# Top-8 value lookup, masked cross-attention and grouped expert feed-forward, with layer norms

A Trainium2 kernel in raw Bass, and a series of changes to it. Each change is traced through the code, then its result is given.

The main loop runs over `TURNS` and pipelines several batches at once: PE computes score, projection, similarity and value matmuls, the Scalar engine copies and exponentiates, the Vector engine selects the top eight, sums and normalises, and Pool gathers rows and clips exponentials. A second phase transposes the stored result, dispatches tokens to slots, and runs 32 quads of expert matrices through `expert_in`, `hidden`, `expert_out` and `expert_evac`. In that phase `hb` has four slots, `set2` has three PSUM areas, and the Scalar and Vector engines take the even and odd quads and units respectively. Every engine has its own instruction stream, and counted semaphores such as `ffn1_pe`, `ffn2_pe`, `clip_done` and `den_full` order writers and readers across engines.

## The inputs

The reference program's inputs, by name, type and shape:

~~~text
x: float32 [16, 256, 256]
ctx_1024: float32 [16, 256, 256]
mask_BxS2_bk1: bool [16, 256]
L0_attn_A: float32 [64, 64]
L0_attn_Bm: float32 [256, 64]
L0_attn_W_imp: float32 [256, 64]
L0_attn_W_router: float32 [64, 256]
L0_attn_compress: float32 [64, 256, 128]
L0_attn_K: float32 [8192, 128]
L0_attn_V: float32 [8192, 256]
L0_xattn_Wq: float32 [256, 1024]
L0_xattn_Wkv: float32 [256, 2048]
L0_xattn_Wo: float32 [1024, 256]
L0_xattn_bo: float32 [256]
L0_ffn_controller: float32 [256, 32, 4]
L0_ffn_f1: float32 [256, 32, 4, 32]
L0_ffn_bias: float32 [32, 4, 32]
L0_ffn_f2: float32 [32, 4, 32, 256]
~~~

## The kernel

This version passes the check below. Parts that the changes do not touch are left out, as marked.

~~~python
from contextlib import ExitStack
import numpy as np
import concourse.bass as bass
from concourse import mybir
F32 = mybir.dt.float32
F32R = mybir.dt.float32r
U32 = mybir.dt.uint32
U8 = mybir.dt.uint8
ALU = mybir.AluOpType
ACT = mybir.ActivationFunctionType
AX = mybir.AxisListType.X
P = 128
B, S, D = 16, 256, 256
KT = D // P
TT = S // P
SD = 64
NC = 64
R = 128
NK = 8192
TOPK = 8
STW = 1024
H, DH = 16, 64
INNER = H * DH
NP = H // 2
GT = 32
SLOTS = 128
F = 32
NG = B * S // GT
NT = B * S // P
NQ = SLOTS // 4
RAD = 16
EPS = 1e-5
K_SCALE = float(R) ** -0.5
A_SCALE = float(DH) ** -0.5
E_LO, E_HI = float(np.exp(np.float32(-5.0))), float(np.exp(np.float32(5.0)))
PRE_PE = {k: n + 1 for n, k in enumerate(("scan1", "scan2", "hproj", "imp_pe", "impT_pe", "nw_pe", "nws_pe"))}
PRE_DVE = {k: n + 1 for n, k in enumerate(("scan1_evac", "scan2_evac", "hm_evac", "imp_max", "imp_sm", "uw_done",
                                           "nw_evac", "nd_done"))}
CB = 512
CH = 2048
NCH = NK // CH
PER = CH // CB
SCORES = NK // CB
NEX = 6
U = 4
NX = 8
NF = 20
NI = 3
AHEAD = 12
# ... lines 50 to 65 left out
JOB = {key: n for n, key in enumerate(key for c in range(-3, B + 1) for key in turn_jobs(c))}
def build(nc, x, xT, ctxT, mcol, A, AT, BmT, WimpT, WrT, comp, KmT, V, Wq, Wk, Wv, Wo, bo, ctrl, f1, fb, f2,
          ident, tie, cidx, out):
    rsc = nc.dram_tensor("den_scratch", [4, P, S], F32, kind="Internal").ap()
    scd = nc.dram_tensor("shared_compress", [B * KT, P * R], F32, kind="Internal").ap()
    x2d = nc.dram_tensor("x2_scratch", [B * S, D], F32, kind="Internal").ap()
    with ExitStack() as ctx:
        names = {}
        def sem(name):
            if name not in names:
                names[name] = ctx.enter_context(nc.semaphore(name))
            return names[name]
        def sb(stack, name, shape, dt=F32):
            return stack.enter_context(nc.sbuf_tensor(name, shape, dt))
        def ps(name, cols):
            return ctx.enter_context(nc.psum_tensor(name, [P, cols], F32))
# ... lines 82 to 134 left out
        cf = sb(work, "cand_idx_f", [P, NCH * 8])
        v8 = sb(work, "top_val", [P, TT, TOPK])
        p8 = sb(work, "top_pos", [P, TOPK], U32)
        eq = sb(work, "pos_onehot", [P, TOPK, NCH * 8])
        i8 = sb(work, "top_idx", [P, TT, TOPK], U32)
        nb = sb(work, "neg_max", [P, TT])
        w8 = sb(work, "top_weight", [P, TT, TOPK])
        wsum = sb(work, "weight_sum", [P, TT, 2])
        vg = sb(work, "v_rows", [P, TOPK, D])
        acc = sb(work, "x_sum", [P, TT, D])
        st = sb(work, "ln_stats", [P, TT, 6])
        ag = sb(work, "ln_aggr", [P, TT, 2])
        ve = sb(work, "ln_var", [P, TT])
        rs = sb(work, "ln_rstd", [P, TT])
        st2 = sb(work, "ln2_stats", [P, TT, 6])
        ag2 = sb(work, "ln2_aggr", [P, TT, 2])
        ve2 = sb(work, "ln2_var", [P, TT])
        rs2 = sb(work, "ln2_rstd", [P, TT])
        x1 = [sb(work, f"x1_{i}", [P, TT, D]) for i in range(2)]
        x1h, x1l = sb(work, "x1T_hi", [P, KT, S], F32R), sb(work, "x1T_lo", [P, KT, S], F32R)
        ct = sb(work, "ctxT_in", [P, KT, S])
        cth, ctl = sb(work, "ctx_hi", [P, KT, S], F32R), sb(work, "ctx_lo", [P, KT, S], F32R)
        kt = sb(work, "kT", [P, NP, S])
        qt = sb(work, "qT_heads", [P, NP, S])
        vv = sb(work, "v", [P, KT, INNER])
        ex = [sb(work, f"exp{i}", [P, KT, S]) for i in range(NEX)]
        rden = eq[:, :, :].rearrange("p k n -> p (k n)")
        main.close()
        exl = ctx.enter_context(ExitStack())
        dtt = sb(exl, "dispatchedT", [P, KT, NG // 2, SLOTS, 2])
        pma = sb(exl, "permT_all", [P, B * S])
        ctr = sb(exl, "controller", [P, KT, SLOTS])
        tiet = sb(exl, "tie", [P, GT])
        fbt = sb(exl, "ffn_bias", [P, NQ])
        xb = [sb(exl, f"x2_tile{u}", [P, D]) for u in range(NX)]
        xbt = [sb(exl, f"x2T_pair{u}", [P, KT, 2, P]) for u in range(2)]
        lg = sb(exl, "logits", [P, 8, GT])
        mx = sb(exl, "logit_max", [P, 8])
# ... lines 173 to 195 left out
        def need(eng, name, v):
            if v > 0:
                eng.wait_ge(sem(name), v)
        def job_bank(key):
            return pp[JOB[key] % 2]
        def job_free(eng, key):
            need(eng, f"proj_free{JOB[key] % 2}", JOB[key] // 2)
        def job_full(eng, key):
            need(eng, f"proj_full{JOB[key] % 2}", JOB[key] // 2 + 1)
        def job_done(eng, key):
            need(eng, f"proj_free{JOB[key] % 2}", JOB[key] // 2 + 1)
        def full(key):
            return sem(f"proj_full{JOB[key] % 2}")
        def free(key):
            return sem(f"proj_free{JOB[key] % 2}")
        def score_block(c, e):
            n = 2 * SCORES * c + 3 * SCORES + AHEAD + e
            return n, n // (2 * SCORES), n // SCORES % TT, n % SCORES
        TURNS = range(-4, B + 1)
        def hidden_done(eng, q):
            need(eng, ("hidden_act", "hidden_dve")[q % 2], q // 2 + 1)
        def unit_done(eng, u):
            need(eng, ("ffn2_act", "ffn2_dve")[u % 2], u // 2 + 1)
        sc_bank = [sp_[0], sp_[1], scp[0][:, 0:512], scp[0][:, 512:1024]]
        STAGES = [(KmT, c, kh[:, c * STW:(c + 1) * STW], kl[:, c * STW:(c + 1) * STW]) for c in range(NK // STW)]
        STAGES += [(w, k, wh[:, n, k, :], wl[:, n, k, :]) for n, w in enumerate((Wq, Wk, Wv)) for k in range(KT)]
        NCS = P * R // 512
        @block.sync
        def _(sp):
            for dst, src in ((pw[:, 1, :], A), (tpw[0][:, :], AT), (bmt[:, :], BmT), (wit[:, :], WimpT),
                             (pw[:, 0, :], ident[0:SD, 0:SD]), (qw[:, 0, :], ident[0:SD, 0:SD]), (idn[:, :], ident)):
                sp.dma_start(dst, src).then_inc(sem("small_in"), 16)
            for q in range(4):
                n = B * S // 4
# ... lines 230 to 245 left out
            for c in TURNS:
# ... lines 247 to 250 left out
                if 0 <= p < B:
                    need(sp, "x2_done", p + 1)
                    sp.dma_start(x2_v[p], x1[p % 2][:, :, :]).then_inc(sem("x2_stored"), 16)
                if 0 <= a + 2 < B:
                    if a + 1 >= 0:
# ... lines 256 to 277 left out
            def quad_load(q):
                need(sp, "ffn2_pe", 2 * (q // 2) + 2 - NF)
                sp.dma_start(f1q[q % NF][:, :, :], f1[:, :, q * P:(q + 1) * P]).then_inc(sem(f"fq_in{q % NF}"), 16)
                sp.dma_start(f2q[q % NF][:, :], f2[q]).then_inc(sem(f"fq_in{q % NF}"), 16)
# ... lines 282 to 304 left out
            for u in range(U):
                sp.wait_ge(sem(f"out_stored{u}"), 16 * NT // U)
        @block.tensor
        def _(pe):
            def mm(o, l, r, start=True, stop=True):
                return nc.tensor.matmul(o, l, r, start=start, stop=stop, skip_group_check=True)
            def mm3(o, lh, ll, rh, rl, first, last):
                mm(o, lh, rh, start=first, stop=False)
                mm(o, lh, rl, start=False, stop=False)
                return mm(o, ll, rh, start=False, stop=last)
# ... lines 315 to 371 left out
            pe.wait_ge(sem("pre_dve"), PRE_DVE["nw_evac"])
            mm(pp[1][0:NC, 0:B], ones[:, :], nw[:, 0, :]).then_inc(sem("pre_pe"), 1)
            pe.wait_ge(sem("pre_dve"), PRE_DVE["nd_done"])
            for n in range(NCS):
# ... lines 376 to 385 left out
            def score(c, e):
                n, batch, tile, r = score_block(c, e)
                if not 0 <= batch < B:
                    return
                if tile == 0 and r == 0:
                    job_done(pe, ("q", batch, 0))
                need(pe, "score_evac", n - 2)
                kc, tc = slice(r * CB, (r + 1) * CB), slice(tile * P, (tile + 1) * P)
                hi, lo = qth[batch % 2][:, tc], qtl[batch % 2][:, tc]
                mm3(scb[n % 3], hi, lo, kh[:, kc], kl[:, kc], True, True).then_inc(sem("score_full"), 1)
            def project(key, weight, cols, rh, rl):
                job_free(pe, key)
                for o in range(2):
                    cs = slice(cols + o * P, cols + (o + 1) * P)
                    for k in range(KT):
                        last = mm3(job_bank(key)[:, o * S:(o + 1) * S], wh[:, weight, k, cs], wl[:, weight, k, cs],
                                   rh[:, k, :], rl[:, k, :], k == 0, k == KT - 1)
                last.then_inc(full(key), 1)
            def x1_transpose(batch, tile):
                need(pe, "x1_done", TT * batch + tile + 1)
                need(pe, "exp_done", H * batch + tile - 1)
                for k in range(KT):
                    last = nc.tensor.transpose(sp_[tile][:, k * P:(k + 1) * P],
                                               x1[batch % 2][:, tile, k * P:(k + 1) * P], idn[:, :])
                last.then_inc(sem("x1T_pe"), 1)
            def sims(c, p):
                if p == 0:
                    for j in range(4):
                        job_done(pe, ("K", c, j))
                        job_done(pe, ("Q", c, j))
                need(pe, "exp_done", H * c + 2 * p)
                for k in range(KT):
                    for o in range(2):
                        r = slice(64 * o, 64 * o + 64)
                        last = mm(sp_[o][:, k * S:(k + 1) * S], kt[r, p, k * P:(k + 1) * P], qt[r, p, :])
                last.then_inc(sem("sim_full"), 1)
            def values(c, p):
                key = ("PV", c, p)
                need(pe, "clip_done", H * c + 2 * p + 2)
                if p == 0:
                    for j in range(4):
                        job_done(pe, ("V", c, j))
                job_free(pe, key)
                for k in range(KT):
                    for o in range(2):
                        h = 2 * p + o
                        last = mm(job_bank(key)[64 * o:64 * o + 64, 0:S], vv[:, k, h * DH:(h + 1) * DH],
                                  ex[(H * c + h) % NEX][:, k, :], start=(k == 0), stop=(k == KT - 1))
                last.then_inc(full(key), 1)
                if p % 2 == 1:
                    j = p // 2
                    if j % 2 == 0:
                        need(pe, "rden_done", 2 * c + j // 2)
                    for k in range(KT):
                        for q in range(4):
                            last = mm(den[32 * q:32 * q + 32, :], sel[:, j % 2, :], ex[(H * c + 4 * j + q) % NEX][:, k, :],
                                      start=(j % 2 == 0 and k == 0), stop=(j % 2 == 1 and k == KT - 1))
                    last.then_inc(sem("den_full"), 1)
            for c in TURNS:
                m, a, p = c + 1, c + 2, c - 1
                cross, mid, prep, out = (0 <= b < B for b in (c, m, a + 1, p))
                if cross:
                    need(pe, "ctx_lo", c + 1)
                for j in range(4):
                    if cross:
                        project(("K", c, j), 1, 2 * j * P, cth, ctl)
                    score(c, j)
                for tile in range(TT):
                    if out:
                        key = ("WO", p, tile)
                        need(pe, "ot_done", 2 * (p + 1))
                        job_free(pe, key)
                        for n in range(NP):
                            last = mm(job_bank(key)[:, 0:D], qt[:, n, tile * P:(tile + 1) * P], wo[:, n, :],
                                      start=(n == 0), stop=(n == NP - 1))
                        last.then_inc(full(key), 1)
                    score(c, 4 + 2 * tile)
                    score(c, 5 + 2 * tile)
                if cross:
                    need(pe, "x1_lo", TT * (c + 1))
                for j in range(4):
                    if cross:
                        project(("Q", c, j), 0, 2 * j * P, x1h, x1l)
                    score(c, 8 + j)
# ... lines 470 to 501 left out
            def x2_transpose(j):
                need(pe, "x2T_evac", j - 1)
                for t in range(2):
                    n = 2 * j + t
                    need(pe, f"xb_in{n % NX}", 16 * (n // NX + 1))
                    for k in range(KT):
                        last = nc.tensor.transpose(sp_[j % 2][:, (2 * k + t) * P:(2 * k + t + 1) * P],
                                                   xb[n % NX][:, k * P:(k + 1) * P], idn[:, :])
                last.then_inc(sem("x2T_pe"), 1)
            def logit(j):
                need(pe, "ctr_in", 16)
                need(pe, "x2T_evac", j + 1)
                need(pe, "logits", j)
                for k in range(KT):
                    last = mm(pp[0][:, 0:2 * P], ctr[:, k, :], xbt[j % 2][:, k, :, :].rearrange("p t s -> p (t s)"),
                              k == 0, k == KT - 1)
                last.then_inc(sem("logit_pe"), 1)
            def perm_transpose(j):
                need(pe, "perm_done", j + 1)
                need(pe, "perm_evac", j)
                for t in range(2):
                    last = nc.tensor.transpose(pp[1][:, t * P:(t + 1) * P], pma[:, (2 * j + t) * P:(2 * j + t + 1) * P],
                                               idn[:, :])
                last.then_inc(sem("perm_pe"), 1)
            def dispatch(j):
                need(pe, "perm_evac", j + 1)
                need(pe, "disp_act", j)
                need(pe, "disp_dve", j)
                for t in range(2):
                    for k in range(KT):
                        c0 = (2 * t + k) * P
                        for g in range(4):
                            r = slice(GT * g, GT * (g + 1))
                            last = mm(bank4[:, g, c0:c0 + SLOTS], xb[(2 * j + t) % NX][r, k * P:(k + 1) * P],
                                      pt[j % 2][r, t, :])
                last.then_inc(sem("disp_pe"), 1)
            def expert_in(q):
                need(pe, f"fq_in{q % NF}", 32 * (q // NF + 1))
                if q >= 2:
                    hidden_done(pe, q - 2)
                for k in range(KT):
                    for s in range(4):
                        r = slice(F * s, F * (s + 1))
                        last = mm(pp[q % 2][r, 0:NG], f1q[q % NF][:, k, r], dtt[:, k, :, 4 * q + s, :], k == 0, k == KT - 1)
                last.then_inc(sem("ffn1_pe"), 1)
            def expert_out(u):
                j, h = u // 2, u % 2
                hidden_done(pe, 2 * j)
                hidden_done(pe, 2 * j + 1)
                if u >= 3:
                    unit_done(pe, u - 3)
                for i in range(2):
                    q = 2 * j + i
                    for k in range(KT):
                        for s in range(2):
                            r = slice(F * (2 * h + s), F * (2 * h + s + 1))
                            c0 = s * CB + (2 * i + k) * NG
                            last = mm(set2[u % 3][:, c0:c0 + NG], f2q[q % NF][r, k * P:(k + 1) * P], hb[q % 4][r, :])
                last.then_inc(sem("ffn2_pe"), 1)
            def inter_transpose(n):
                need(pe, "inter_evac", n - 2)
                for g in range(4):
                    for k in range(KT):
                        c0 = g * D + k * P
                        last = nc.tensor.transpose(set2[n % 3][:, c0:c0 + P], dtt[:, k, 2 * n + g // 2, :, g % 2], idn[:, :])
                last.then_inc(sem("inter_pe"), 1)
            def collect(n):
                need(pe, "inter_evac", n + 1)
                need(pe, "sum3", n - 1)
                for g in range(4):
                    t0 = n * P + GT * g
                    last = mm(pp[n % 2][GT * g:GT * (g + 1), 0:D], pma[:, t0:t0 + GT], it_[n % NI][:, g, :])
                last.then_inc(sem("comb_pe"), 1)
            pe.wait_ge(sem("x2_stored"), 16 * B)
# ... lines 576 to 579 left out
                    x2_transpose(j + 2)
                if 0 <= j + 1 < B:
                    logit(j + 1)
                if 0 <= j < B:
                    perm_transpose(j)
            pe.wait_ge(sem("disp_act"), B)
            pe.wait_ge(sem("disp_dve"), B)
            for j in range(-1, NQ // 2):
                if 2 * j + 3 < NQ:
                    expert_in(2 * j + 2)
                    expert_in(2 * j + 3)
                if j >= 0:
                    expert_out(2 * j)
                    expert_out(2 * j + 1)
            unit_done(pe, NQ - 2)
            unit_done(pe, NQ - 1)
            for n in range(-1, NT):
                if n + 1 < NT:
                    inter_transpose(n + 1)
                if n >= 0:
                    collect(n)
        @block.scalar
        def _(act):
            for n, (src, c, hi, lo) in enumerate(STAGES):
                if n >= 2:
                    act.wait_ge(sem("stage_split"), n - 1)
                    act.wait_ge(sem("stage_hi"), n - 1)
                act.dma_start(stg[n % 2][:, :], src[:, c * STW:(c + 1) * STW]).then_inc(sem(f"stage_in{n % 2}"), 16)
                if n >= 1:
                    m = n - 1
                    act.wait_ge(sem(f"stage_in{m % 2}"), 16 * (m // 2 + 1))
                    nc.scalar.copy(STAGES[m][2], stg[m % 2][:, :]).then_inc(sem("stage_hi"), 1)
            m = len(STAGES) - 1
            act.wait_ge(sem(f"stage_in{m % 2}"), 16 * (m // 2 + 1))
            nc.scalar.copy(STAGES[m][2], stg[m % 2][:, :]).then_inc(sem("stage_hi"), 1)
            for dst, src in ((wo[:, :, :], Wo), (bob[:, :], bo), (cix[:, :, :], cidx), (mcu[:, :, :], mcol)):
                act.dma_start(dst, src).then_inc(sem("main_const"), 16)
            for n in range(4):
                act.wait_ge(sem("router_sub"), n + 1)
# ... lines 619 to 623 left out
            for n in range(NCS):
                act.wait_ge(sem("comp_used"), n + 1)
                if n >= 4:
                    act.wait_ge(sem(f"sc_store{n % 4}"), 16 * (n // 4))
                nc.scalar.copy(scs[n % 4], sc_bank[n % 4][0:B * KT, :]).then_inc(sem("sc_evac"), 1)
            act.wait_ge(sem("stage_split"), len(STAGES))
            for n in range(4):
                act.wait_ge(sem(f"sc_store{n}"), 16 * NCS // 4)
            act.wait_ge(sem("main_ready"), 1)
            def weights8(batch, tile):
                need(act, "idx_done", TT * batch + tile + 1)
                nc.scalar.activation(w8[:, tile, :], v8[:, tile, :], ACT.Exp, bias=nb[:, tile:tile + 1], scale=K_SCALE,
                                     accum_out=wsum[:, tile, 0:1]).then_inc(sem("w8_exp"), 1)
            def score_out(c, e):
                n, batch, tile, r = score_block(c, e)
                if not 0 <= batch < B:
                    return
                need(act, "score_full", n + 1)
                if n % PER == 0:
                    need(act, "cand_done", n // PER - 1)
                i = n % PER
                nc.scalar.copy(srow[n // PER % 2][:, i * CB:(i + 1) * CB], scb[n % 3]).then_inc(sem("score_evac"), 1)
            def x1_hi(batch, tile):
                need(act, "x1T_pe", TT * batch + tile + 1)
                nc.scalar.copy(x1h[:, :, tile * P:(tile + 1) * P],
                               sp_[tile][:, 0:D].rearrange("p (k s) -> p k s", k=KT)).then_inc(sem("x1_hi"), 1)
            def heads_out(key, to):
                job_full(act, key)
                nc.scalar.copy(to, job_bank(key)[:, :]).then_inc(free(key), 1)
            for c in TURNS:
                m, a = c + 1, c + 2
# ... lines 655 to 668 left out
                if prep:
                    key = ("q", a + 1, 0)
                    job_full(act, key)
                    nc.scalar.copy(qth[(a + 1) % 2][:, :], job_bank(key)[:, 0:S]).then_inc(sem("q_hi"), 1)
                for n in range(NP):
                    if cross:
# ... lines 675 to 682 left out
                    if cross and n:
                        key = ("PV", c, n - 1)
                        job_full(act, key)
                        nc.scalar.copy(qt[:, n - 1, :], job_bank(key)[:, 0:S]).then_inc(free(key), 1)
                    if mid and n == 1:
                        need(act, "ct_in", 16 * (m + 1))
                        nc.scalar.copy(cth[:, :, :], ct[:, :, :]).then_inc(sem("ctx_hi"), 1)
                if cross:
                    key = ("PV", c, NP - 1)
                    job_full(act, key)
                    nc.scalar.copy(qt[:, NP - 1, :], job_bank(key)[:, 0:S]).then_inc(free(key), 1)
                for j in range(4):
                    if mid:
                        heads_out(("V", m, j), vv[:, j // 2, 512 * (j % 2):512 * (j % 2) + 512])
                    score_out(c, 28 + j)
                    if 0 <= a < B and j == 1:
                        weights8(a, 0)
                if mid:
                    x1_hi(m, 0)
                    x1_hi(m, 1)
            def x2T_out(j):
                need(act, "x2T_pe", j + 1)
                need(act, "logit_pe", j - 1)
                nc.scalar.copy(xbt[j % 2][:, :, :, :].rearrange("p k t s -> p (k t s)"), sp_[j % 2])\
                    .then_inc(sem("x2T_evac"), 1)
            def perm_out(j):
                need(act, "perm_pe", j + 1)
                need(act, "disp_pe", j - 1)
                nc.scalar.copy(pt[j % 2][:, :, :].rearrange("p t s -> p (t s)"), pp[1][:, 0:2 * P])\
                    .then_inc(sem("perm_evac"), 1)
            def disp_out(j):
                need(act, "disp_pe", j + 1)
                for t in range(2):
                    last = nc.scalar.copy(dtt[:, :, 4 * j + 2 * t + 0, :, :],
                                          bank4[:, 0:2, t * D:(t + 1) * D].rearrange("p g (k s) -> p k s g", k=KT))
                last.then_inc(sem("disp_act"), 1)
            def hidden(q):
                need(act, "ffn1_pe", q + 1)
                need(act, "ffn2_pe", 2 * (q // 2 - 1))
                nc.scalar.activation(hb[q % 4][:, :], pp[q % 2][:, 0:NG], ACT.Relu, bias=fbt[:, q:q + 1])\
                    .then_inc(sem("hidden_act"), 1)
            def expert_evac(u):
                need(act, "ffn2_pe", u + 1)
                src = set2[u % 3].rearrange("p (s i k n g) -> p i k n s g", s=2, i=2, k=KT, g=2)
                for i in range(2):
                    s0 = 4 * u + 4 * i
                    for k in range(KT):
                        last = nc.scalar.copy(dtt[:, k, :, s0:s0 + 2, :], src[:, i, k])
                last.then_inc(sem("ffn2_act"), 1)
            def inter_out(n):
                need(act, "inter_pe", n + 1)
                need(act, "comb_pe", n - NI + 1)
                for i in range(2):
                    last = nc.scalar.copy(it_[n % NI][:, 2 * i:2 * i + 2, :].rearrange("p g d -> p (g d)"),
                                          set2[n % 3][:, i * CB:(i + 1) * CB])
                last.then_inc(sem("inter_evac"), 1)
            act.wait_ge(sem("x2_stored"), 16 * B)
            for j in range(-2, B + 1):
                if j >= 1:
                    disp_out(j - 1)
# ... lines 743 to 747 left out
            for j in range(-1, NQ // 2):
                if 2 * j + 3 < NQ:
                    hidden(2 * j + 2)
                if j >= 0:
                    expert_evac(2 * j)
            for n in range(NT):
                inter_out(n)
        @block.vector
        def _(dve):
            def after(name, ins, n):
                ins.then_inc(sem(name), 1)
                dve.wait_ge(sem(name), n)
# ... lines 760 to 832 left out
            def own(ins):
                n_own[0] += 1
                ins.then_inc(sem("own"), 1)
                dve.wait_ge(sem("own"), n_own[0])
            def candidates(c, s):
                g = NCH * TT * c + 3 * NCH + AHEAD // PER + s
                batch, tile, i = g // (NCH * TT), g // NCH % TT, g % NCH
                if not 0 <= batch < B:
                    return
                cs = slice(8 * i, 8 * i + 8)
                need(dve, "score_evac", PER * (g + 1))
                own(nc.vector.max(cv[:, tile, cs], srow[g % 2][:, :]))
                nc.vector.max_index(ci[:, tile, cs], cv[:, tile, cs], srow[g % 2][:, :]).then_inc(sem("cand_done"), 1)
            def merge(batch, tile):
                need(dve, "cand_done", NCH * (TT * batch + tile + 1))
                need(dve, "rden_stored", 32 * (batch - 2 + tile))
                own(nc.vector.max(v8[:, tile, :], cv[:, tile, :]))
                nc.vector.tensor_scalar(nb[:, tile:tile + 1], v8[:, tile, 0:1], -K_SCALE, None, ALU.mult)
                own(nc.vector.max_index(p8[:, :], v8[:, tile, :], cv[:, tile, :]))
                nc.vector.tensor_tensor(cf[:, :], ci[:, tile, :], cix[:, 0, :], ALU.add)
                own(nc.vector.tensor_tensor(eq[:, :, :], cix[:, 1, :].unsqueeze(1).to_broadcast([P, TOPK, NCH * 8]),
                                            p8[:, :].unsqueeze(2).to_broadcast([P, TOPK, NCH * 8]), ALU.is_equal))
                own(nc.vector.tensor_tensor(eq[:, :, :], eq[:, :, :],
                                            cf[:, :].unsqueeze(1).to_broadcast([P, TOPK, NCH * 8]), ALU.mult))
                with nc.allow_low_precision(reason="one index below 2^24 and zeros: exact"):
                    nc.vector.tensor_reduce(i8[:, tile, :], eq[:, :, :], AX, ALU.add).then_inc(sem("idx_done"), 1)
            def value_sum(batch, tile, ks):
                if ks[0] == 0:
                    need(dve, "w8_exp", TT * batch + tile + 1)
                    own(nc.vector.reciprocal(wsum[:, tile, 1:2], wsum[:, tile, 0:1]))
                    own(nc.vector.tensor_scalar(w8[:, tile, :], w8[:, tile, :], wsum[:, tile, 1:2], None, ALU.mult))
                    need(dve, f"xn_in{tile}", 16 * (batch + 1))
                    need(dve, "vg_in", 16 * TOPK * (TT * batch + tile + 1))
                for k in ks:
                    own(nc.vector.scalar_tensor_tensor(acc[:, tile, :], vg[:, k, :], w8[:, tile, k:k + 1],
                                                       acc[:, tile, :], ALU.mult, ALU.add))
                if ks[-1] == TOPK - 1:
                    own(nc.vector.bn_stats(st[:, tile, :], acc[:, tile, :]))
                    own(nc.vector.bn_aggr(ag[:, tile, :], st[:, tile, :]))
                    nc.vector.tensor_scalar(ve[:, tile:tile + 1], ag[:, tile, 1:2], EPS, None, ALU.add)\
                        .then_inc(sem("sum_done"), 1)
            def value_norm(batch, tile):
                need(dve, "rstd1", TT * batch + tile + 1)
                need(dve, "x2_stored", 16 * (batch - 1))
                nc.vector.tensor_scalar(x1[batch % 2][:, tile, :], acc[:, tile, :], ag[:, tile, 0:1],
                                        rs[:, tile:tile + 1], ALU.subtract, ALU.mult).then_inc(sem("x1_done"), 1)
            def x1_lo(batch, tile):
                need(dve, "x1_hi", TT * batch + tile + 1)
                ts = slice(tile * P, (tile + 1) * P)
                nc.vector.tensor_tensor(x1l[:, :, ts], sp_[tile][:, 0:D].rearrange("p (k s) -> p k s", k=KT),
                                        x1h[:, :, ts].bitcast(F32), ALU.subtract).then_inc(sem("x1_lo"), 1)
            def den_inverse(c, h):
                n = 2 * c + h
                need(dve, "den_full", 2 * n + 2)
                need(dve, "rden_stored", 16 * n)
                need(dve, "idx_done", min(TT * (c + 2) + 1, TT * B))
                nc.vector.reciprocal(rden, den).then_inc(sem("rden_done"), 1)
            for c in TURNS:
                m, a, p = c + 1, c + 2, c - 1
                cross, mid, attn, prep, out = (0 <= b < B for b in (c, m, a, a + 1, p))
                if mid:
                    value_sum(m, 0, range(TOPK))
                candidates(c, 0)
                if mid:
                    merge(m, 1)
                if out:
                    z = x1[p % 2]
                    need(dve, "bo_done", p + 1)
                    for tile in range(TT):
                        key = ("WO", p, tile)
                        job_full(dve, key)
                        nc.vector.tensor_tensor(z[:, tile, :], job_bank(key)[:, 0:D], z[:, tile, :], ALU.add)\
                            .then_inc(free(key), 1)
                candidates(c, 1)
                if out:
                    for tile in range(TT):
                        job_done(dve, ("WO", p, tile))
                        own(nc.vector.bn_stats(st2[:, tile, :], z[:, tile, :]))
                        own(nc.vector.bn_aggr(ag2[:, tile, :], st2[:, tile, :]))
                    nc.vector.tensor_scalar(ve2[:, :], ag2[:, :, 1], EPS, None, ALU.add).then_inc(sem("sum2_done"), 1)
                candidates(c, 2)
                if prep:
                    key = ("q", a + 1, 0)
                    need(dve, "q_hi", a + 2)
                    nc.vector.tensor_tensor(qtl[(a + 1) % 2][:, :], job_bank(key)[:, 0:S],
                                            qth[(a + 1) % 2][:, :].bitcast(F32), ALU.subtract).then_inc(free(key), 1)
                if out:
                    need(dve, "rstd2", p + 1)
# ... lines 921 to 924 left out
                candidates(c, 3)
                if mid:
                    value_norm(m, 0)
                    value_sum(m, 1, range(TOPK))
                candidates(c, 4)
                if attn:
# ... lines 931 to 935 left out
                candidates(c, 5)
                if cross:
                    den_inverse(c, 1)
                candidates(c, 6)
                candidates(c, 7)
                if mid:
                    x1_lo(m, 0)
                    x1_lo(m, 1)
            def perm(j):
                need(dve, "logit_pe", j + 1)
                src = pp[0][:, 0:2 * P].rearrange("p (g t) -> p g t", t=GT)
                after("logits", nc.vector.tensor_tensor(lg[:, :, :], src,
                                                        tiet[:, :].unsqueeze(1).to_broadcast([P, 8, GT]), ALU.add), j + 1)
                own(nc.vector.tensor_reduce(mx[:, :], lg[:, :, :], AX, ALU.max))
                after("perm_done", nc.vector.tensor_tensor(
                    pma[:, 2 * j * P:2 * (j + 1) * P].rearrange("p (g t) -> p g t", t=GT), lg[:, :, :],
                    mx[:, :].unsqueeze(2).to_broadcast([P, 8, GT]), ALU.is_equal), j + 1)
            def disp_out(j):
                need(dve, "disp_pe", j + 1)
                for t in range(2):
                    last = nc.vector.tensor_copy(dtt[:, :, 4 * j + 2 * t + 1, :, :],
                                                 bank4[:, 2:4, t * D:(t + 1) * D].rearrange("p g (k s) -> p k s g", k=KT))
                last.then_inc(sem("disp_dve"), 1)
            def hidden(q):
                need(dve, "ffn1_pe", q + 1)
                need(dve, "ffn2_pe", 2 * (q // 2 - 1))
                nc.vector.tensor_scalar(hb[q % 4][:, :], pp[q % 2][:, 0:NG], fbt[:, q:q + 1], 0.0, ALU.add, ALU.max)\
                    .then_inc(sem("hidden_dve"), 1)
            def expert_evac(u):
                need(dve, "ffn2_pe", u + 1)
                src = set2[u % 3].rearrange("p (s i k n g) -> p i k n s g", s=2, i=2, k=KT, g=2)
                for i in range(2):
                    s0 = 4 * u - 2 + 4 * i
                    for k in range(KT):
                        last = nc.vector.tensor_copy(dtt[:, k, :, s0:s0 + 2, :], src[:, i, k])
                last.then_inc(sem("ffn2_dve"), 1)
            def residual(n):
                u = n % U
                need(dve, "comb_pe", n + 1)
                need(dve, f"xb_in{n % NX}", 16 * (NT // NX + n // NX + 1))
                after("sum3", nc.vector.tensor_tensor(zz[u][:, :], pp[n % 2][:, 0:D], xb[n % NX][:, :], ALU.add), n + 1)
                own(nc.vector.bn_stats(st3[u][:, :], zz[u][:, :]))
                need(dve, "rstd3", n - U + 1)
                nc.vector.bn_aggr(ag3[u][:, :], st3[u][:, :]).then_inc(sem("aggr3"), 1)
            def norm3(n):
                u = n % U
                need(dve, "aggr3", n + 1)
                need(dve, "rstd3", n + 1)
                need(dve, f"out_stored{u}", 16 * (n // U))
                nc.vector.tensor_scalar(oo[u][:, :], zz[u][:, :], ag3[u][:, 0:1], rs3[u][:, :], ALU.subtract,
                                        ALU.mult).then_inc(sem("out_done"), 1)
# ... lines 987 to 999 left out
            for n in range(NT + 2):
                if n < NT:
                    residual(n)
                if n >= 2:
                    norm3(n - 2)
        @block.gpsimd
        def _(pool):
            for n, (src, c, hi, lo) in enumerate(STAGES):
                pool.wait_ge(sem("stage_hi"), n + 1)
                nc.gpsimd.tensor_tensor(lo, stg[n % 2][:, :], hi.bitcast(F32), ALU.subtract)\
                    .then_inc(sem("stage_split"), 1)
            pool.wait_ge(sem("main_ready"), 1)
            def gather(batch, tile, ks):
                if ks[0] == 0:
                    need(pool, "sum_done", TT * batch + tile)
                    need(pool, "idx_done", TT * batch + tile + 1)
                for k in ks:
                    pool.indirect_dma_start(out=vg[:, k, :], out_offset=None, in_=V_rows,
                                            in_offset=bass.IndirectOffsetOnAxis(ap=i8[:, tile, k:k + 1], axis=0))\
                        .then_inc(sem("vg_in"), 16)
            def rstd1(batch, tile):
                need(pool, "sum_done", TT * batch + tile + 1)
                nc.gpsimd.tensor_tensor(rs[:, tile:tile + 1], ve[:, tile:tile + 1], neghalf[:, 0:1], ALU.pow)\
                    .then_inc(sem("rstd1"), 1)
            for c in TURNS:
                m, a, p = c + 1, c + 2, c - 1
                cross, mid, attn, out = (0 <= b < B for b in (c, m, a, p))
                if mid:
                    rstd1(m, 0)
                if cross:
                    need(pool, "x1T_pe", TT * (c + 1))
                    for tile in range(TT):
                        last = nc.gpsimd.tensor_tensor(x1[c % 2][:, tile, :], x1[c % 2][:, tile, :], bob[:, :], ALU.add)
                    last.then_inc(sem("bo_done"), 1)
                if mid:
                    gather(m, 1, range(TOPK))
                if out:
                    need(pool, "sum2_done", p + 1)
                    nc.gpsimd.tensor_tensor(rs2[:, :], ve2[:, :], neghalf[:, :], ALU.pow).then_inc(sem("rstd2"), 1)
                for h in range(H):
                    if cross:
                        i = H * c + h
                        need(pool, "exp_done", i + 1)
                        for k in range(KT):
                            last = nc.gpsimd.tensor_scalar(ex[i % NEX][:, k, :], ex[i % NEX][:, k, :], ub[:, k, c:c + 1],
                                                           E_LO, ALU.min, ALU.max)
                        last.then_inc(sem("clip_done"), 1)
                    if mid and h == 5:
                        need(pool, "ctx_hi", m + 1)
                        nc.gpsimd.tensor_tensor(ctl[:, :, :], ct[:, :, :], cth[:, :, :].bitcast(F32), ALU.subtract)\
                            .then_inc(sem("ctx_lo"), 1)
                    if mid and h == 9:
                        rstd1(m, 1)
                for half in range(2):
                    if cross:
                        need(pool, "rb_in", 64 * (2 * c + half + 1))
                        for n in (4 * half + 2, 4 * half + 3):
                            job_done(pool, ("PV", c, n))
                        hs = slice(4 * half, 4 * half + 4)
                        nc.gpsimd.tensor_tensor(qt[:, hs, :], qt[:, hs, :], kt[:, hs, :], ALU.mult)\
                            .then_inc(sem("ot_done"), 1)
                    if attn:
                        gather(a, 0, range(4 * half, 4 * half + 4))
            for n in range(NT):
                u = n % U
                need(pool, "aggr3", n + 1)
                need(pool, "out_done", n - U + 1)
                nc.gpsimd.tensor_scalar(ve3[u][:, :], ag3[u][:, 1:2], EPS, None, ALU.add).then_inc(sem("var3"), 1)
                need(pool, "var3", n + 1)
                nc.gpsimd.tensor_tensor(rs3[u][:, :], ve3[u][:, :], neghalf[:, 0:1], ALU.pow).then_inc(sem("rstd3"), 1)
def kernel(**inp):
    import concourse.bacc as _bacc
    from concourse import mybir as _mybir
    from concourse.bass_utils import run_bass_kernel_spmd as _run
    def tiled(w):
        n = w.shape[1]
        return w.reshape(KT, P, n).transpose(1, 0, 2)
# ... lines 1077 to 1083 left out
    arrays = {
# ... lines 1085 to 1097 left out
        "Wk": tiled(wkv[:, :INNER]).reshape(P, KT * INNER),
        "Wv": tiled(wkv[:, INNER:]).reshape(P, KT * INNER),
        "Wo": a["L0_xattn_Wo"].reshape(NP, P, D).transpose(1, 0, 2),
        "bo": np.broadcast_to(bo[None, :], (P, D)),
        "ctrl": tiled(a["L0_ffn_controller"].reshape(D, SLOTS)),
        "f1": tiled(a["L0_ffn_f1"].reshape(D, SLOTS * F)),
        "fb": a["L0_ffn_bias"].reshape(NQ, P).T,
        "f2": a["L0_ffn_f2"].reshape(NQ, P, D),
        "ident": np.eye(P, dtype=np.float32),
        "tie": np.broadcast_to(np.linspace(0.0, 1e-6, GT, dtype=np.float32)[None], (P, GT)),
        "cidx": np.broadcast_to(off[None], (P, 2, NCH * 8)),
    }
    nc = _bacc.Bacc("TRN2", target_bir_lowering=False, num_devices=1)
    feed, args = {}, []
    for name, v in arrays.items():
        v = np.ascontiguousarray(v)
        feed[f"in_{name}"] = v
        args.append(nc.dram_tensor(f"in_{name}", v.shape, _mybir.dt.from_np(v.dtype), kind="ExternalInput").ap())
    o = nc.dram_tensor("out_x3", (B * S, D), _mybir.dt.float32, kind="ExternalOutput").ap()
    build(nc, *args, o)
    r = _run(nc, [feed], core_ids=[0])
    return r.results[0]["out_x3"].reshape(B, S, D)
~~~

## The check

Each version is built for the chip and then run in the instruction-level simulator with its race detector on. The run must end, and the outputs must be finite and agree with the reference within bounds. A version can fail by a data race (a PSUM bank conflict among them), a semaphore race, a deadlock, NaN or inf, wrong values, a read of memory that it has not written, or a refusal by the build. The simulator fills memory that was never written with NaN and refuses most reads of bytes that still belong to an earlier tile.

## Change 1, to the kernel above

~~~diff
--- before.py
+++ after.py
@@ -887,22 +887,25 @@
                 need(dve, "rden_stored", 16 * n)
                 need(dve, "idx_done", min(TT * (c + 2) + 1, TT * B))
                 nc.vector.reciprocal(rden, den).then_inc(sem("rden_done"), 1)
+            def residual2(batch, tile, z):
+                key = ("WO", batch, tile)
+                job_full(dve, key)
+                nc.vector.tensor_tensor(z[:, tile, :], job_bank(key)[:, 0:D], z[:, tile, :], ALU.add)\
+                    .then_inc(free(key), 1)
             for c in TURNS:
                 m, a, p = c + 1, c + 2, c - 1
                 cross, mid, attn, prep, out = (0 <= b < B for b in (c, m, a, a + 1, p))
                 if mid:
                     value_sum(m, 0, range(TOPK))
                 candidates(c, 0)
+                z = x1[p % 2]
+                if out:
+                    need(dve, "bo_done", p + 1)
+                    residual2(p, 0, z)
                 if mid:
                     merge(m, 1)
                 if out:
-                    z = x1[p % 2]
-                    need(dve, "bo_done", p + 1)
-                    for tile in range(TT):
-                        key = ("WO", p, tile)
-                        job_full(dve, key)
-                        nc.vector.tensor_tensor(z[:, tile, :], job_bank(key)[:, 0:D], z[:, tile, :], ALU.add)\
-                            .then_inc(free(key), 1)
+                    residual2(p, 1, z)
                 candidates(c, 1)
                 if out:
                     for tile in range(TT):
@@ -958,11 +961,11 @@
                 last.then_inc(sem("disp_dve"), 1)
             def hidden(q):
                 need(dve, "ffn1_pe", q + 1)
-                need(dve, "ffn2_pe", 2 * (q // 2 - 1))
+                need(dve, "ffn2_pe", q // 2 - 1)
                 nc.vector.tensor_scalar(hb[q % 4][:, :], pp[q % 2][:, 0:NG], fbt[:, q:q + 1], 0.0, ALU.add, ALU.max)\
                     .then_inc(sem("hidden_dve"), 1)
             def expert_evac(u):
-                need(dve, "ffn2_pe", u + 1)
+                need(dve, "ffn2_pe", u // 2 + 1)
                 src = set2[u % 3].rearrange("p (s i k n g) -> p i k n s g", s=2, i=2, k=KT, g=2)
                 for i in range(2):
                     s0 = 4 * u - 2 + 4 * i
@@ -1024,13 +1027,13 @@
             for c in TURNS:
                 m, a, p = c + 1, c + 2, c - 1
                 cross, mid, attn, out = (0 <= b < B for b in (c, m, a, p))
-                if mid:
-                    rstd1(m, 0)
                 if cross:
                     need(pool, "x1T_pe", TT * (c + 1))
                     for tile in range(TT):
                         last = nc.gpsimd.tensor_tensor(x1[c % 2][:, tile, :], x1[c % 2][:, tile, :], bob[:, :], ALU.add)
                     last.then_inc(sem("bo_done"), 1)
+                if mid:
+                    rstd1(m, 0)
                 if mid:
                     gather(m, 1, range(TOPK))
                 if out:
@@ -1050,6 +1053,8 @@
                             .then_inc(sem("ctx_lo"), 1)
                     if mid and h == 9:
                         rstd1(m, 1)
+                if attn:
+                    gather(a, 0, range(0, 5))
                 for half in range(2):
                     if cross:
                         need(pool, "rb_in", 64 * (2 * c + half + 1))
@@ -1058,8 +1063,8 @@
                         hs = slice(4 * half, 4 * half + 4)
                         nc.gpsimd.tensor_tensor(qt[:, hs, :], qt[:, hs, :], kt[:, hs, :], ALU.mult)\
                             .then_inc(sem("ot_done"), 1)
-                    if attn:
-                        gather(a, 0, range(4 * half, 4 * half + 4))
+                    if attn and half == 0:
+                        gather(a, 0, range(5, TOPK))
             for n in range(NT):
                 u = n % U
                 need(pool, "aggr3", n + 1)
~~~

The change hoists the first `residual2` above `merge`, moves `rstd1` and part of the tile-0 gather in the Pool stream, and lowers the `ffn2_pe` counts awaited by the Vector engine's `hidden` and `expert_evac`. Two things are to be checked: whether `hidden` rewrites `hb[q % 4]` only after its earlier readers finish, and whether `expert_evac(u)` reads `set2[u % 3]` only after unit `u`'s matmuls finish.

The Vector engine's `hidden(q)` overwrites `hb[q % 4]`, last filled for quad q - 4. For q = 5 the readers are units 0 and 1, and the lowered `ffn2_pe` count is 1. The function still waits for `ffn1_pe` at 6. PE raises that in `expert_in(5)`, issued in step j = 1, after `expert_out(0)` and `expert_out(1)` of step 0. The Trainium skill's page "TensorE: Matmul & The Clock Gate" states that matmuls complete in program order, so both readers have finished. Every later odd q follows the same arithmetic.

Each `expert_out(u)` raises `ffn2_pe` once, so unit u is finished only at u + 1. The Vector engine evacuates odd units and now waits for u // 2 + 1. At u = 1 that is 1, which unit 0 supplies. The `ffn1_pe` count of 4 in `hidden(3)` is reached before `expert_out(0)`. At u = 31 the count is 16, and even `ffn1_pe` 32 is reached before `expert_out(28)`. So the copy of unit 1 reads `set2[1]` with no order against PE's writes to the same PSUM banks.

Verdict: it fails with a data race.

Result: the version failed with a data race.

~~~text
PsumBankConflict: PSUM bank conflict (core 0): DVE READ(score_bank) and the earlier PE WRITE(score_bank) both use PSUM bank 2, partitions 0-31, and nothing orders them: the earlier instruction is PE instruction #6008 and engine DVE is only synchronized with PE instructions through #6001. Two engines may not access one 2048-byte PSUM bank within the same 32-partition quadrant at the same time, reads included and whether or not their bytes overlap (here partitions 0-127 on PE and 0-127 on DVE): the bank is one single-ported RAM per partition and the hardware does not arbitrate. On trn2 the NEFF runs to completion and NRT reports TRAINIUM_NC_ERROR_TYPE_PSUM_COLLISION (NRT_EXEC_COMPLETED_WITH_ERR, code 1004), a colliding read can return corrupted data and a colliding Activation or DVE write is mostly dropped; measured for every pairing of a PE write, an Activation read or write and a DVE read or write in one block, clean across quadrants and across banks. Order the two with a semaphore wait, or put them on different banks. (neuron-cc's scheduler fences such pairs, in a pass concourse does not run; Tile serializes the accesses to each PSUM bank.)
[cut]
~~~

## Change 2, to the kernel above

~~~diff
--- before.py
+++ after.py
@@ -722,12 +722,11 @@
                 nc.scalar.activation(hb[q % 4][:, :], pp[q % 2][:, 0:NG], ACT.Relu, bias=fbt[:, q:q + 1])\
                     .then_inc(sem("hidden_act"), 1)
             def expert_evac(u):
-                need(act, "ffn2_pe", u + 1)
+                need(act, "ffn2_pe", u // 2 + 1)
                 src = set2[u % 3].rearrange("p (s i k n g) -> p i k n s g", s=2, i=2, k=KT, g=2)
                 for i in range(2):
                     s0 = 4 * u + 4 * i
-                    for k in range(KT):
-                        last = nc.scalar.copy(dtt[:, k, :, s0:s0 + 2, :], src[:, i, k])
+                    last = nc.scalar.copy(dtt[:, :, :, s0:s0 + 2, :], src[:, i])
                 last.then_inc(sem("ffn2_act"), 1)
             def inter_out(n):
                 need(act, "inter_pe", n + 1)
@@ -887,22 +886,25 @@
                 need(dve, "rden_stored", 16 * n)
                 need(dve, "idx_done", min(TT * (c + 2) + 1, TT * B))
                 nc.vector.reciprocal(rden, den).then_inc(sem("rden_done"), 1)
+            def residual2(batch, tile, z):
+                key = ("WO", batch, tile)
+                job_full(dve, key)
+                nc.vector.tensor_tensor(z[:, tile, :], job_bank(key)[:, 0:D], z[:, tile, :], ALU.add)\
+                    .then_inc(free(key), 1)
             for c in TURNS:
                 m, a, p = c + 1, c + 2, c - 1
                 cross, mid, attn, prep, out = (0 <= b < B for b in (c, m, a, a + 1, p))
                 if mid:
                     value_sum(m, 0, range(TOPK))
                 candidates(c, 0)
+                z = x1[p % 2]
+                if out:
+                    need(dve, "bo_done", p + 1)
+                    residual2(p, 0, z)
                 if mid:
                     merge(m, 1)
                 if out:
-                    z = x1[p % 2]
-                    need(dve, "bo_done", p + 1)
-                    for tile in range(TT):
-                        key = ("WO", p, tile)
-                        job_full(dve, key)
-                        nc.vector.tensor_tensor(z[:, tile, :], job_bank(key)[:, 0:D], z[:, tile, :], ALU.add)\
-                            .then_inc(free(key), 1)
+                    residual2(p, 1, z)
                 candidates(c, 1)
                 if out:
                     for tile in range(TT):
@@ -1024,13 +1026,13 @@
             for c in TURNS:
                 m, a, p = c + 1, c + 2, c - 1
                 cross, mid, attn, out = (0 <= b < B for b in (c, m, a, p))
-                if mid:
-                    rstd1(m, 0)
                 if cross:
                     need(pool, "x1T_pe", TT * (c + 1))
                     for tile in range(TT):
                         last = nc.gpsimd.tensor_tensor(x1[c % 2][:, tile, :], x1[c % 2][:, tile, :], bob[:, :], ALU.add)
                     last.then_inc(sem("bo_done"), 1)
+                if mid:
+                    rstd1(m, 0)
                 if mid:
                     gather(m, 1, range(TOPK))
                 if out:
@@ -1050,6 +1052,8 @@
                             .then_inc(sem("ctx_lo"), 1)
                     if mid and h == 9:
                         rstd1(m, 1)
+                if attn:
+                    gather(a, 0, range(0, 5))
                 for half in range(2):
                     if cross:
                         need(pool, "rb_in", 64 * (2 * c + half + 1))
@@ -1058,8 +1062,8 @@
                         hs = slice(4 * half, 4 * half + 4)
                         nc.gpsimd.tensor_tensor(qt[:, hs, :], qt[:, hs, :], kt[:, hs, :], ALU.mult)\
                             .then_inc(sem("ot_done"), 1)
-                    if attn:
-                        gather(a, 0, range(4 * half, 4 * half + 4))
+                    if attn and half == 0:
+                        gather(a, 0, range(5, TOPK))
             for n in range(NT):
                 u = n % U
                 need(pool, "aggr3", n + 1)
~~~

The change merges the Scalar engine's two `expert_evac` copies per `i` into one, lowers its `ffn2_pe` count, hoists `residual2`, and reorders Pool's `rstd1` and gathers. Two things are to be checked: whether `expert_evac(u)` reads `set2[u % 3]` only after unit `u`'s matmuls finish, and whether the merged copy's patterns on `dtt` and `src` are legal and pair the same elements.

PE's step j issues `expert_in(2 * j + 2)`, `expert_in(2 * j + 3)`, `expert_out(2 * j)` and `expert_out(2 * j + 1)`, and each unit adds one to `ffn2_pe`. The Scalar engine evacuates the even units. Its new count is 1 at u = 0, which unit 0 supplies. At u = 2 it is 2, which units 0 and 1 supply. `hidden(4)`, just before it in the Scalar loop, waits for `ffn1_pe` 5 and `ffn2_pe` 2, and PE lines ahead of `expert_out(2)` supply both. Nothing therefore orders the read of `set2[2]` behind unit 2's matmuls.

In `dtt` one `k` spans 64 * 128 * 2 = 16384 elements and one `n` spans 256, so 64 steps of `n` end where the next `k` begins. In `src` a `k` is 128 columns and an `n` is 2, again 64 to a `k`. Both sides run k, n, s, g over 512 elements, so the merged copy pairs the right elements. It reads them too early: PE and the Scalar engine use the same PSUM banks unordered, and `dtt` can take old sums.

Verdict: it fails with a data race.

Result: the version failed with a data race.

~~~text
PsumBankConflict: PSUM bank conflict (core 0): Activation READ(sim_bank) and the earlier PE WRITE(sim_bank) both use PSUM bank 4, partitions 0-31, and nothing orders them: the earlier instruction is PE instruction #6032 and engine Activation is only synchronized with PE instructions through #6017. Two engines may not access one 2048-byte PSUM bank within the same 32-partition quadrant at the same time, reads included and whether or not their bytes overlap (here partitions 0-127 on PE and 0-127 on Activation): the bank is one single-ported RAM per partition and the hardware does not arbitrate. On trn2 the NEFF runs to completion and NRT reports TRAINIUM_NC_ERROR_TYPE_PSUM_COLLISION (NRT_EXEC_COMPLETED_WITH_ERR, code 1004), a colliding read can return corrupted data and a colliding Activation or DVE write is mostly dropped; measured for every pairing of a PE write, an Activation read or write and a DVE read or write in one block, clean across quadrants and across banks. Order the two with a semaphore wait, or put them on different banks. (neuron-cc's scheduler fences such pairs, in a pass concourse does not run; Tile serializes the accesses to each PSUM bank.)
[cut]
~~~

## Change 3, to the kernel above

~~~diff
--- before.py
+++ after.py
@@ -157,7 +157,9 @@
         kt = sb(work, "kT", [P, NP, S])
         qt = sb(work, "qT_heads", [P, NP, S])
         vv = sb(work, "v", [P, KT, INNER])
-        ex = [sb(work, f"exp{i}", [P, KT, S]) for i in range(NEX)]
+        exs = sb(work, "exp", [P, NEX, KT, S])
+        ex = [exs[:, i] for i in range(NEX)]
+        es = sb(work, "exp_sum", [P, 4, S])
         rden = eq[:, :, :].rearrange("p k n -> p (k n)")
         main.close()
         exl = ctx.enter_context(ExitStack())
@@ -436,10 +438,9 @@
                     j = p // 2
                     if j % 2 == 0:
                         need(pe, "rden_done", 2 * c + j // 2)
-                    for k in range(KT):
-                        for q in range(4):
-                            last = mm(den[32 * q:32 * q + 32, :], sel[:, j % 2, :], ex[(H * c + 4 * j + q) % NEX][:, k, :],
-                                      start=(j % 2 == 0 and k == 0), stop=(j % 2 == 1 and k == KT - 1))
+                    need(pe, "exp_summed", NP * c + 2 * j + 2)
+                    for q in range(4):
+                        last = mm(den[32 * q:32 * q + 32, :], sel[:, j % 2, :], es[:, q, :], start=(j % 2 == 0), stop=(j % 2 == 1))
                     last.then_inc(sem("den_full"), 1)
             for c in TURNS:
                 m, a, p = c + 1, c + 2, c - 1
@@ -887,22 +888,25 @@
                 need(dve, "rden_stored", 16 * n)
                 need(dve, "idx_done", min(TT * (c + 2) + 1, TT * B))
                 nc.vector.reciprocal(rden, den).then_inc(sem("rden_done"), 1)
+            def residual2(batch, tile, z):
+                key = ("WO", batch, tile)
+                job_full(dve, key)
+                nc.vector.tensor_tensor(z[:, tile, :], job_bank(key)[:, 0:D], z[:, tile, :], ALU.add)\
+                    .then_inc(free(key), 1)
             for c in TURNS:
                 m, a, p = c + 1, c + 2, c - 1
                 cross, mid, attn, prep, out = (0 <= b < B for b in (c, m, a, a + 1, p))
                 if mid:
                     value_sum(m, 0, range(TOPK))
                 candidates(c, 0)
+                z = x1[p % 2]
+                if out:
+                    need(dve, "bo_done", p + 1)
+                    residual2(p, 0, z)
                 if mid:
                     merge(m, 1)
                 if out:
-                    z = x1[p % 2]
-                    need(dve, "bo_done", p + 1)
-                    for tile in range(TT):
-                        key = ("WO", p, tile)
-                        job_full(dve, key)
-                        nc.vector.tensor_tensor(z[:, tile, :], job_bank(key)[:, 0:D], z[:, tile, :], ALU.add)\
-                            .then_inc(free(key), 1)
+                    residual2(p, 1, z)
                 candidates(c, 1)
                 if out:
                     for tile in range(TT):
@@ -1024,13 +1028,13 @@
             for c in TURNS:
                 m, a, p = c + 1, c + 2, c - 1
                 cross, mid, attn, out = (0 <= b < B for b in (c, m, a, p))
-                if mid:
-                    rstd1(m, 0)
                 if cross:
                     need(pool, "x1T_pe", TT * (c + 1))
                     for tile in range(TT):
                         last = nc.gpsimd.tensor_tensor(x1[c % 2][:, tile, :], x1[c % 2][:, tile, :], bob[:, :], ALU.add)
                     last.then_inc(sem("bo_done"), 1)
+                if mid:
+                    rstd1(m, 0)
                 if mid:
                     gather(m, 1, range(TOPK))
                 if out:
@@ -1044,12 +1048,20 @@
                             last = nc.gpsimd.tensor_scalar(ex[i % NEX][:, k, :], ex[i % NEX][:, k, :], ub[:, k, c:c + 1],
                                                            E_LO, ALU.min, ALU.max)
                         last.then_inc(sem("clip_done"), 1)
+                    if cross and h % 2 == 1:
+                        need(pool, "clip_done", H * c + h + 1)
+                        need(pool, "den_full", 4 * c + h // 4)
+                        i = H * c + h - 1
+                        nc.gpsimd.tensor_tensor(es[:, i % 4:i % 4 + 2, :], exs[:, i % NEX:i % NEX + 2, 0, :],
+                                                exs[:, i % NEX:i % NEX + 2, 1, :], ALU.add).then_inc(sem("exp_summed"), 1)
                     if mid and h == 5:
                         need(pool, "ctx_hi", m + 1)
                         nc.gpsimd.tensor_tensor(ctl[:, :, :], ct[:, :, :], cth[:, :, :].bitcast(F32), ALU.subtract)\
                             .then_inc(sem("ctx_lo"), 1)
                     if mid and h == 9:
                         rstd1(m, 1)
+                if attn:
+                    gather(a, 0, range(0, 5))
                 for half in range(2):
                     if cross:
                         need(pool, "rb_in", 64 * (2 * c + half + 1))
@@ -1058,8 +1070,8 @@
                         hs = slice(4 * half, 4 * half + 4)
                         nc.gpsimd.tensor_tensor(qt[:, hs, :], qt[:, hs, :], kt[:, hs, :], ALU.mult)\
                             .then_inc(sem("ot_done"), 1)
-                    if attn:
-                        gather(a, 0, range(4 * half, 4 * half + 4))
+                    if attn and half == 0:
+                        gather(a, 0, range(5, TOPK))
             for n in range(NT):
                 u = n % U
                 need(pool, "aggr3", n + 1)
@@ -1107,7 +1119,7 @@
         "tie": np.broadcast_to(np.linspace(0.0, 1e-6, GT, dtype=np.float32)[None], (P, GT)),
         "cidx": np.broadcast_to(off[None], (P, 2, NCH * 8)),
     }
-    nc = _bacc.Bacc("TRN2", target_bir_lowering=False, num_devices=1)
+    nc = _bacc.Bacc("TRN2", target_bir_lowering=False, num_devices=1, dynamic_dma_scratch_size=8192)
     feed, args = {}, []
     for name, v in arrays.items():
         v = np.ascontiguousarray(v)
~~~

The change has Pool sum each head's two `ex` halves into `es` for the `den` matmuls, halves the DMA scratch, and reorders `residual2`, `rstd1` and gathers. Two things are to be checked: whether the `den_full` and `exp_summed` waits protect `es` without Pool and PE blocking each other, and whether each `ex` slot is refilled only after Pool's sum has read it.

Pool raises `exp_summed` once per head pair, so after h = 4j + 3 it stands at NP * c + 2 * j + 2, the count PE awaits before group j's `den` matmuls. Each group refills the four rows of `es`. Before each sum Pool awaits `den_full` at 4 * c + j, supplied by group j - 1's last matmul, so no row is overwritten unread. When PE reaches its wait, `values` has already seen `clip_done` H * c + 4 * j + 4, and Pool needs only group j - 1's matmuls, earlier in PE's stream. The `rden_done` wait at even j depends on `den_inverse`, whose counts are `den_full`, `rden_stored` and `idx_done`, none raised by Pool. The printed Vector waits on Pool ahead of it, such as `vg_in` and tile 0's `rstd1`, are met by Pool lines before that turn's head loop.

Pool's sum reads `exs` slots i % 6 and i % 6 + 1 with i even, inside the six. No hunk touches the filling of `ex`. The kernel at the top is given as race-free, so each refill is ordered behind that group's `den` matmuls, which read the slot there. Those matmuls keep their place and now follow the `exp_summed` wait, so a refill also follows Pool's sum. The hoisted `residual2(p, 0)` awaits a `WO` job that PE issues right after `score(c, 3)`, whose evacuation `candidates(c, 0)` already awaited, and the moved gather keeps its `sum_done` and `idx_done` waits.

Verdict: it passes the check.

Result: the version passed the check.

## Change 4, on top of change 3

~~~diff
--- before.py
+++ after.py
@@ -157,9 +157,7 @@
         kt = sb(work, "kT", [P, NP, S])
         qt = sb(work, "qT_heads", [P, NP, S])
         vv = sb(work, "v", [P, KT, INNER])
-        exs = sb(work, "exp", [P, NEX, KT, S])
-        ex = [exs[:, i] for i in range(NEX)]
-        es = sb(work, "exp_sum", [P, 4, S])
+        ex = [sb(work, f"exp{i}", [P, KT, S]) for i in range(NEX)]
         rden = eq[:, :, :].rearrange("p k n -> p (k n)")
         main.close()
         exl = ctx.enter_context(ExitStack())
@@ -438,9 +436,10 @@
                     j = p // 2
                     if j % 2 == 0:
                         need(pe, "rden_done", 2 * c + j // 2)
-                    need(pe, "exp_summed", NP * c + 2 * j + 2)
-                    for q in range(4):
-                        last = mm(den[32 * q:32 * q + 32, :], sel[:, j % 2, :], es[:, q, :], start=(j % 2 == 0), stop=(j % 2 == 1))
+                    for k in range(KT):
+                        for q in range(4):
+                            last = mm(den[32 * q:32 * q + 32, :], sel[:, j % 2, :], ex[(H * c + 4 * j + q) % NEX][:, k, :],
+                                      start=(j % 2 == 0 and k == 0), stop=(j % 2 == 1 and k == KT - 1))
                     last.then_inc(sem("den_full"), 1)
             for c in TURNS:
                 m, a, p = c + 1, c + 2, c - 1
@@ -590,13 +589,12 @@
                     expert_in(2 * j + 2)
                     expert_in(2 * j + 3)
                 if j >= 0:
-                    expert_out(2 * j)
-                    expert_out(2 * j + 1)
+                    expert_out(j)
             unit_done(pe, NQ - 2)
             unit_done(pe, NQ - 1)
-            for n in range(-1, NT):
-                if n + 1 < NT:
-                    inter_transpose(n + 1)
+            for n in range(-2, NT):
+                if n + 2 < NT:
+                    inter_transpose(n + 2)
                 if n >= 0:
                     collect(n)
         @block.scalar
@@ -719,7 +717,7 @@
                 last.then_inc(sem("disp_act"), 1)
             def hidden(q):
                 need(act, "ffn1_pe", q + 1)
-                need(act, "ffn2_pe", 2 * (q // 2 - 1))
+                need(act, "ffn2_pe", q // 2 - 1)
                 nc.scalar.activation(hb[q % 4][:, :], pp[q % 2][:, 0:NG], ACT.Relu, bias=fbt[:, q:q + 1])\
                     .then_inc(sem("hidden_act"), 1)
             def expert_evac(u):
@@ -1048,12 +1046,6 @@
                             last = nc.gpsimd.tensor_scalar(ex[i % NEX][:, k, :], ex[i % NEX][:, k, :], ub[:, k, c:c + 1],
                                                            E_LO, ALU.min, ALU.max)
                         last.then_inc(sem("clip_done"), 1)
-                    if cross and h % 2 == 1:
-                        need(pool, "clip_done", H * c + h + 1)
-                        need(pool, "den_full", 4 * c + h // 4)
-                        i = H * c + h - 1
-                        nc.gpsimd.tensor_tensor(es[:, i % 4:i % 4 + 2, :], exs[:, i % NEX:i % NEX + 2, 0, :],
-                                                exs[:, i % NEX:i % NEX + 2, 1, :], ALU.add).then_inc(sem("exp_summed"), 1)
                     if mid and h == 5:
                         need(pool, "ctx_hi", m + 1)
                         nc.gpsimd.tensor_tensor(ctl[:, :, :], ct[:, :, :], cth[:, :, :].bitcast(F32), ALU.subtract)\
@@ -1119,7 +1111,7 @@
         "tie": np.broadcast_to(np.linspace(0.0, 1e-6, GT, dtype=np.float32)[None], (P, GT)),
         "cidx": np.broadcast_to(off[None], (P, 2, NCH * 8)),
     }
-    nc = _bacc.Bacc("TRN2", target_bir_lowering=False, num_devices=1, dynamic_dma_scratch_size=8192)
+    nc = _bacc.Bacc("TRN2", target_bir_lowering=False, num_devices=1)
     feed, args = {}, []
     for name, v in arrays.items():
         v = np.ascontiguousarray(v)
~~~

The change returns the denominators to direct `ex` matmuls, issues one `expert_out(j)` per step, runs `inter_transpose` two ahead, and lowers the Scalar `hidden` count on `ffn2_pe`. Two things are to be checked: whether `hidden` rewrites `hb[q % 4]` only after its last reader, and whether PE issues every unit that `expert_evac` and `unit_done` wait for.

`expert_out(u)` reads quads 2 * (u // 2) and the one after, so units 0 and 1 both read `hb[0]` as filled by `hidden(0)`. PE's step now issues one unit, `expert_out(j)`: unit 0 in step 0, and unit 1 in step 1 behind `expert_in(4)` and `expert_in(5)`. The Scalar engine's `hidden(4)` rewrites `hb[0]`. It waits for `ffn1_pe` 5, supplied by `expert_in(4)`, and for `ffn2_pe` 4 // 2 - 1 = 1, supplied by unit 0. The `expert_evac(0)` before it also asks for 1. All of these precede unit 1, so the write is unordered against unit 1's reads of `hb[0]`.

PE's j ends at 15, so units 16 to 31 are never issued, while `expert_evac(30)` awaits `ffn2_pe` 31. The streams jam sooner. In step 3 `expert_in(9)` awaits `hidden(7)`, the Vector engine's `hidden(7)` awaits `ffn2_pe` 4, and unit 3, the fourth increment, stands behind `expert_in(9)`. That circle closes in step 3; the unordered write to `hb[0]` comes first, in step 1.

Verdict: it fails with a data race.

Result: the version failed with a data race.

~~~text
RaceCondition: Single-core race (core 0)
WRITE(hidden0) without proper synchronization with prior op READ(hidden0) which is PE instruction #6020, but this WRITE is only synchronized with PE instructions through #6009.
Prior Instruction I-8729 :  PE Matmult out=[dt.float32@score_bank_set+1152:[[2048, 128], [1, 128]]] in=[dt.float32@hidden0_set+8192:[[128, 32], [1, 128]], dt.float32@f2_quad0_set+16512:[[256, 32], [1, 128]]] start_tensor_calc=True stop_tensor_calc=True tile_size=(32, 128) tile_position=(64, 0) 
Current Instruction I-12634 : ACT Activation wait:S[ffn2_pe]>=1 out=[dt.float32@hidden0_set:[[128, 128], [1, 128]]] in=[dt.float32@proj_bank0_set:[[512, 128], [1, 128]], dt.float32@ffn_bias_set+4:[[32, 128], [1, 1]], 1, 0] func=ActivationFunctionType.Relu  update:S[hidden_act]++1
~~~

## Change 5, on top of change 3

~~~diff
--- before.py
+++ after.py
@@ -157,9 +157,7 @@
         kt = sb(work, "kT", [P, NP, S])
         qt = sb(work, "qT_heads", [P, NP, S])
         vv = sb(work, "v", [P, KT, INNER])
-        exs = sb(work, "exp", [P, NEX, KT, S])
-        ex = [exs[:, i] for i in range(NEX)]
-        es = sb(work, "exp_sum", [P, 4, S])
+        ex = [sb(work, f"exp{i}", [P, KT, S]) for i in range(NEX)]
         rden = eq[:, :, :].rearrange("p k n -> p (k n)")
         main.close()
         exl = ctx.enter_context(ExitStack())
@@ -438,9 +436,10 @@
                     j = p // 2
                     if j % 2 == 0:
                         need(pe, "rden_done", 2 * c + j // 2)
-                    need(pe, "exp_summed", NP * c + 2 * j + 2)
-                    for q in range(4):
-                        last = mm(den[32 * q:32 * q + 32, :], sel[:, j % 2, :], es[:, q, :], start=(j % 2 == 0), stop=(j % 2 == 1))
+                    for k in range(KT):
+                        for q in range(4):
+                            last = mm(den[32 * q:32 * q + 32, :], sel[:, j % 2, :], ex[(H * c + 4 * j + q) % NEX][:, k, :],
+                                      start=(j % 2 == 0 and k == 0), stop=(j % 2 == 1 and k == KT - 1))
                     last.then_inc(sem("den_full"), 1)
             for c in TURNS:
                 m, a, p = c + 1, c + 2, c - 1
@@ -1048,12 +1047,6 @@
                             last = nc.gpsimd.tensor_scalar(ex[i % NEX][:, k, :], ex[i % NEX][:, k, :], ub[:, k, c:c + 1],
                                                            E_LO, ALU.min, ALU.max)
                         last.then_inc(sem("clip_done"), 1)
-                    if cross and h % 2 == 1:
-                        need(pool, "clip_done", H * c + h + 1)
-                        need(pool, "den_full", 4 * c + h // 4)
-                        i = H * c + h - 1
-                        nc.gpsimd.tensor_tensor(es[:, i % 4:i % 4 + 2, :], exs[:, i % NEX:i % NEX + 2, 0, :],
-                                                exs[:, i % NEX:i % NEX + 2, 1, :], ALU.add).then_inc(sem("exp_summed"), 1)
                     if mid and h == 5:
                         need(pool, "ctx_hi", m + 1)
                         nc.gpsimd.tensor_tensor(ctl[:, :, :], ct[:, :, :], cth[:, :, :].bitcast(F32), ALU.subtract)\
@@ -1119,7 +1112,7 @@
         "tie": np.broadcast_to(np.linspace(0.0, 1e-6, GT, dtype=np.float32)[None], (P, GT)),
         "cidx": np.broadcast_to(off[None], (P, 2, NCH * 8)),
     }
-    nc = _bacc.Bacc("TRN2", target_bir_lowering=False, num_devices=1, dynamic_dma_scratch_size=8192)
+    nc = _bacc.Bacc("TRN2", target_bir_lowering=False, num_devices=1)
     feed, args = {}, []
     for name, v in arrays.items():
         v = np.ascontiguousarray(v)
~~~

The change removes `es` and Pool's exponential sums, feeds the `den` matmuls from separate `ex` tiles again, and restores the default DMA scratch size. Two things are to be checked: whether each `ex` slot is clipped before and kept until the `den` matmuls read it, and whether the `start` and `stop` flags accumulate every `k` and `j` term in each quadrant of `den`.

`values(c, p)` waits for `clip_done` at H * c + 2 * p + 2. At p = 2 * j + 1 this is H * c + 4 * j + 4, so all four heads of group j are clipped before the `den` matmuls later in that function. Four consecutive heads occupy four different slots of `NEX` = 6. No hunk touches the filling of `ex`, and the printed lines that clip and read it, with the `den_full` increment, now match the kernel at the top word for word. That kernel is given as passing the race detector, so its refills are ordered behind these same reads at this place in PE's stream.

Each quadrant q of `den` receives four matmuls: two `k` for even j, two for odd j. `start` is true only at even j and k = 0, `stop` only at odd j and k = 1. The Trainium skill's page "PSUM — Partial Sum Buffer" states that a starting matmul clears written bits only in the 32-partition quadrants it writes. Starting the next quadrant thus leaves this sum alone, and the remaining three matmuls add to it.

Verdict: it passes the check.

Result: the version passed the check.

## Change 6, on top of change 3

~~~diff
--- before.py
+++ after.py
@@ -727,8 +727,7 @@
                 src = set2[u % 3].rearrange("p (s i k n g) -> p i k n s g", s=2, i=2, k=KT, g=2)
                 for i in range(2):
                     s0 = 4 * u + 4 * i
-                    for k in range(KT):
-                        last = nc.scalar.copy(dtt[:, k, :, s0:s0 + 2, :], src[:, i, k])
+                    last = nc.scalar.copy(dtt[:, :, :, s0:s0 + 2, :], src[:, i])
                 last.then_inc(sem("ffn2_act"), 1)
             def inter_out(n):
                 need(act, "inter_pe", n + 1)
@@ -962,7 +961,7 @@
                 last.then_inc(sem("disp_dve"), 1)
             def hidden(q):
                 need(dve, "ffn1_pe", q + 1)
-                need(dve, "ffn2_pe", 2 * (q // 2 - 1))
+                need(dve, "ffn2_pe", q // 2 - 1)
                 nc.vector.tensor_scalar(hb[q % 4][:, :], pp[q % 2][:, 0:NG], fbt[:, q:q + 1], 0.0, ALU.add, ALU.max)\
                     .then_inc(sem("hidden_dve"), 1)
             def expert_evac(u):
~~~

The change merges the Scalar engine's two `expert_evac` copies per `i` into one over both `k`, and lowers the `ffn2_pe` count awaited by the Vector engine's `hidden`. Two things are to be checked: whether the merged copy's patterns on `dtt` and `src` are legal and pair the same elements, and whether `hidden` rewrites `hb[q % 4]` only after the units reading its old contents finish.

`dtt` is [P, 2, 64, 128, 2], so one `k` is 16384 elements, one `n` is 256, and 64 steps of `n` end exactly where the next `k` begins. `s` and `g` cover four adjacent elements. In `src[:, i]` a `k` is 128 columns and an `n` is 2, which folds into 128 steps of 2, followed by two steps of 512 and two of 1. Three free dimensions suffice on either side. Both patterns run k, n, s, g over 512 elements, so every element reaches the place that its own `k` copy gave it. The Scalar wait stays at u + 1.

The Vector engine's `hidden(q)` rewrites `hb[q % 4]`, read for quad q - 4. At q = 5 the readers are units 0 and 1, and the lowered count is 1. The wait on `ffn1_pe` at 6 remains, raised by `expert_in(5)` in PE's step 1, behind both units of step 0. The Trainium skill's page "TensorE: Matmul & The Clock Gate" gives in-order completion of matmuls, so both reads are over. For q = 2j + 3 the units through 2j - 1 precede `expert_in(q)` likewise.

Verdict: it passes the check.

Result: the version passed the check.
